# A change to a kernel

A Trainium2 kernel in raw Bass. Each change is traced through the code before it is run; then its result is given, and at the end why.

## The inputs

The reference program's inputs, by name, type and shape:

~~~text
x: float32 [8, 256, 128]
ctx_1024: float32 [8, 64, 128]
mask_SxS2_if1: int32 [256, 64]
mask_BxS2_bk0: bool [8, 64]
L0_xattn_w_sim: float32 [384]
L0_xattn_b_sim: float32 [1]
L0_xattn_W_qv: float32 [512, 128]
L0_xattn_b_qv: float32 [128]
L0_ffn_gate_w: float32 [128, 8]
L0_ffn_gate_b: float32 [8]
L0_ffn_w1: float32 [8, 128, 512]
L0_ffn_b1: float32 [8, 512]
L0_ffn_w2: float32 [8, 512, 128]
L0_ffn_b2: float32 [8, 128]
L1_xattn_Wq: float32 [128, 128]
L1_xattn_bq: float32 [128]
L1_xattn_Wk: float32 [128, 128]
L1_xattn_bk: float32 [128]
L1_xattn_Wv: float32 [128, 128]
L1_xattn_bv: float32 [128]
L1_xattn_Wo: float32 [128, 128]
L1_xattn_bo: float32 [128]
L1_ffn_bn_gamma: float32 [128]
L1_ffn_bn_beta: float32 [128]
L1_ffn_w_q: float32 [2048, 128]
L1_ffn_keys_p: float32 [8, 32, 2, 128]
L1_ffn_down: float32 [8192, 128]
L1_ffn_up: float32 [8192, 128]
L2_xattn_q_w: float32 [128, 128]
L2_xattn_q_b: float32 [128]
L2_xattn_kv_w: float32 [128, 256]
L2_xattn_kv_b: float32 [256]
L2_xattn_proj_w: float32 [128, 128]
L2_xattn_proj_b: float32 [128]
L2_ffn_router_w0: float32 [128, 32]
L2_ffn_wg0: float32 [32, 128, 64]
L2_ffn_wu0: float32 [32, 128, 64]
L2_ffn_wd0: float32 [32, 64, 128]
L2_ffn_router_w1: float32 [128, 32]
L2_ffn_wg1: float32 [32, 128, 64]
L2_ffn_wu1: float32 [32, 128, 64]
L2_ffn_wd1: float32 [32, 64, 128]
L3_xattn_Wq: float32 [128, 1024]
L3_xattn_bq: float32 [1024]
L3_xattn_Wk: float32 [128, 1024]
L3_xattn_bk: float32 [1024]
L3_xattn_Wv: float32 [128, 1024]
L3_xattn_bv: float32 [1024]
L3_xattn_Wo: float32 [1024, 128]
L3_xattn_bo: float32 [128]
L3_xattn_ln_gamma: float32 [128]
L3_xattn_ln_beta: float32 [128]
L3_ffn_gate_w: float32 [64, 128]
L3_ffn_gate_bias: float32 [64]
L3_ffn_We_gate: float32 [64, 128, 64]
L3_ffn_We_up: float32 [64, 128, 64]
L3_ffn_We_down: float32 [64, 64, 128]
L3_ffn_Ws_gate: float32 [128, 64]
L3_ffn_Ws_up: float32 [128, 64]
L3_ffn_Ws_down: float32 [64, 128]
~~~

## The kernel

This version passes the check below. Parts that the changes do not touch are left out, as marked.

~~~python
from contextlib import ExitStack
import concourse.bass as bass
from concourse import mybir
F32 = mybir.dt.float32
F32R = mybir.dt.float32r
BF16 = mybir.dt.bfloat16
I32 = mybir.dt.int32
U32 = mybir.dt.uint32
U8 = mybir.dt.uint8
ALU = mybir.AluOpType
ACT = mybir.ActivationFunctionType
AX = mybir.AxisListType
P = 128
D = 128
B, S, C = 8, 256, 64
T = B * S
NT = T // P
BLK = 512
NB = T // BLK
TPB = BLK // P
H = 16
HC = H * C
# ... lines 23 to 25 left out
E0, F0, K0 = 8, 512, 4
E2, E3, FH = 32, 64, 64
# ... lines 28 to 31 left out
class Tally:
    def __init__(self, eng, sem):
        self.eng, self.sem, self.n = eng, sem, 0
    def mark(self, ins):
        ins.then_inc(self.sem, 1)
# ... lines 37 to 40 left out
    def settle(self, ins):
        self.mark(ins)
        self.wait()
# ... lines 44 to 48 left out
def known(n, least):
    return not isinstance(n, int) or n >= least
# ... lines 51 to 64 left out
COLS = {}
# ... lines 66 to 76 left out
class Core:
# ... lines 78 to 84 left out
        self.X = sb("X", [P, NT, D])
        self.XN = sb("XN", [P, NT, D])
        self.XT = sb("XT", [P, T])
# ... lines 88 to 95 left out
        self.head16 = sb("head16", [P, H])
        self.head2 = sb("head2", [P, 2])
        self.iota = sb("iota", [P, E2])
        self.before = sb("before", [P, G3 * G3])
        self.gates = sb("gates", [P, 2 * E2 + E3])
        self.eps = sb("eps", [P, 1])
        self.cols = sb("cols", [P, NCOLS])
        self.rows = sb("rows", [P, NROWS])
        self.ctxT = sb("ctxT", [P, B * C])
        self.stats = sb("stats", [P, NT, 6])
        self.mom = sb("mom", [P, 8, NT])
        self.region = {"RA": self.RA, "RB": self.RB, "RC": self.RC, "XT": self.XT}
        self.PS = ctx.enter_context(nc.psum_tensor("PS", [P, 8, BLK], F32))
# ... lines 109 to 111 left out
    def sem(self, name):
        self.own_sems.append(self.nc.alloc_semaphore(name=name))
        return self.own_sems[-1]
# ... lines 115 to 120 left out
    def col(self, name, k=0):
        at, _ = COLS[name]
        return self.cols[:, at + k:at + k + 1]
# ... lines 124 to 131 left out
class Norm:
    def __init__(self, k, name, src, turn=True, counted=False):
        self.k, self.src, self.turn = k, src, turn
        self.counted = counted
        self.var_ready = k.sem(f"{name}_var_ready")
        self.std_ready = k.sem(f"{name}_std_ready")
        self.xn_ready = k.sem(f"{name}_xn_ready")
        self.xt_turned = k.sem(f"{name}_xt_turned")
# ... lines 140 to 158 stand in the diff
                own.mark(dve.bn_stats(st[:, i * 4 + r, :], nm.src[:, i * 4 + r, :]))
        own.leave(NT // 4)
    if not nm.counted:
        own.wait()
    own.mark(dve.tensor_tensor(mean2, st[:, :, 1], st[:, :, 4], ALU.add))
    own.mark(dve.tensor_tensor(dif, st[:, :, 1], st[:, :, 4], ALU.subtract))
    own.settle(dve.tensor_tensor(m2, st[:, :, 2], st[:, :, 5], ALU.add))
    own.mark(dve.tensor_scalar(mean, mean2, 0.5, None, ALU.mult))
    own.settle(dve.scalar_tensor_tensor(difsq, dif, D / 4.0, dif, ALU.mult, ALU.mult))
    dve.tensor_tensor(var, difsq, m2, ALU.add).then_inc(nm.var_ready, 1)
    dve.wait_ge(nm.std_ready, 1)
    own.settle(dve.reciprocal(rstd, std))
    for t in range(NT):
        dve.tensor_scalar(k.XN[:, t, :], nm.src[:, t, :], mean[:, t:t + 1], rstd[:, t:t + 1],
                          ALU.subtract, ALU.mult).then_inc(nm.xn_ready, 1)
def norm_scalar(act, k, nm, between=None):
    act.wait_ge(nm.var_ready, 1)
    act.activation(k.mom[:, 6, :], k.mom[:, 4, :], ACT.Sqrt, bias=k.eps[:, 0:1],
                   scale=1.0 / D).then_inc(nm.std_ready, 1)
    if nm.turn:
        for b in range(NB):
# ... lines 180 to 182 left out
            act.activation(k.XT[:, bass.ts(b, BLK)], k.PS[:, b, :], ACT.Copy).then_inc(nm.xt_ready, 1)
def norm_tensor(pe, k, nm, between=None):
    for t in range(NT):
        pe.wait_ge(nm.xn_ready, t + 1)
        mm = pe.transpose(k.PS[:, t // TPB, bass.ts(t % TPB, P)], k.XN[:, t, :], k.identf[:])
# ... lines 188 to 191 left out
def setup(k):
    nc, dram = k.nc, k.dram
    k.made, k.zeroed = k.lasting_sem("constants_made"), k.lasting_sem("zeroed")
    k.x_loaded = [k.lasting_sem(f"x_loaded{q}") for q in range(NB)]
# ... lines 196 to 213 left out
    with nc.Block() as block:
        @block.sync
        def _(sp):
            xv = dram["x"].rearrange("(t p) d -> p t d", p=P)
            for q in range(NB):
                sp.dma_start(k.X[:, 4 * q:4 * q + 4, :], xv[:, 4 * q:4 * q + 4, :]).then_inc(k.x_loaded[q], 16)
# ... lines 220 to 225 left out
def loads(sp, k):
    dram = k.dram
    sp.dma_start(k.ctxT[:], dram["ctxT"]).then_inc(k.ctx_loaded, 16)
    sp.dma_start(k.cols[:], dram["cols"]).then_inc(k.small_loaded, 16)
    sp.dma_start(k.rows[:], dram["rows"].broadcast_to([P, NROWS])).then_inc(k.small_loaded, 16)
    sp.dma_start(k.gates[:, 0:2 * E2], dram["router2"]).then_inc(k.small_loaded, 16)
    sp.dma_start(k.gates[:, 2 * E2:], dram["gw3"]).then_inc(k.small_loaded, 16)
# ... lines 233 to 247 left out
def fills(dve, k):
    dve.memset(k.eps[:], EPS).then_inc(k.zeroed, 1)
    dve.memset(k.head16[:], 1.0).then_inc(k.zeroed, 1)
# ... lines 251 to 257 left out
def constants(pool, k, own):
# ... lines 259 to 261 left out
    own.settle(pool.affine_select(out=k.identb[:], in_=k.identb[:], compare_op=ALU.not_equal, fill=1.0, base=0,
                                  pattern=[[-1, P]], channel_multiplier=1))
    pool.wait_ge(k.zeroed, 5)
    own.settle(pool.affine_select(out=k.head16[:], in_=k.head16[:], compare_op=ALU.is_ge, fill=0.0, base=0,
                                  pattern=[[-(P // H), H]], channel_multiplier=1))
    own.settle(pool.affine_select(out=k.head16[:], in_=k.head16[:], compare_op=ALU.is_ge, fill=0.0,
                                  base=P // H - 1, pattern=[[P // H, H]], channel_multiplier=-1))
    own.settle(pool.memset(k.head2[0:64, 0:1], 1.0))
    own.settle(pool.memset(k.head2[64:P, 1:2], 1.0))
    own.settle(pool.memset(k.before[:], 1.0))
    own.settle(pool.affine_select(out=k.before[:], in_=k.before[:], compare_op=ALU.is_gt, fill=0.0, base=0,
                                  pattern=[[1, G3], [-1, G3]], channel_multiplier=0))
    for part in range(PARTS):
        own.settle(pool.affine_select(out=k.pair_sel[:], in_=k.pair_sel[:], compare_op=ALU.not_equal,
                                      fill=1.0, base=-part * E2, pattern=[[-2, PAIRS], [-1, 2], [0, FH]],
                                      channel_multiplier=1))
        own.settle(pool.affine_select(out=k.one_sel[:], in_=k.one_sel[:], compare_op=ALU.not_equal,
                                      fill=1.0, base=-part * E0, pattern=[[-1, E0], [0, P]],
                                      channel_multiplier=1))
def similarity_attention(k):
    nc, PS, RB = k.nc, k.PS, k.RB
    nm = Norm(k, "l0x", k.X)
    vec, gps = k.sem("l0x_vector"), k.sem("l0x_gpsimd")
    w_ready, sim_ready = k.sem("l0x_w_ready"), k.sem("l0x_sim_ready")
    max_ready, shifted, exped = k.sem("l0x_max_ready"), k.sem("l0x_shifted"), k.sem("l0x_exped")
    a_ready, at_turned, at_ready = k.sem("l0x_a_ready"), k.sem("l0x_at_turned"), k.sem("l0x_at_ready")
    mt_ready, bshift, bexp = k.sem("l0x_mt_ready"), k.sem("l0x_bshift"), k.sem("l0x_bexp")
# ... lines 289 to 295 stand in the diff
    w14 = RB[:, 3328:4352].rearrange("p (b n) -> p b n", b=B)
    AT = RB[0:C, 4352:6400]
# ... lines 298 to 302 left out
    batt = k.RW[0:B, 64:64 + S]
# ... lines 304 to 309 left out
    SIM, MT, BC, HC = 4, 6, 6, 7
    sim_ps = PS[:, SIM:SIM + 2, :].rearrange("p a (t c) -> p (a t) c", c=C)
    q2 = qmax.rearrange("p (b j) -> p j b", j=2)
    with nc.Block() as block:
# ... lines 314 to 317 left out
        def _(pool):
# ... lines 319 to 323 left out
            pool.tensor_tensor(k.X[:], k.X[:], over(k.row("b_qv"), 1, NT), ALU.add).then_inc(biased, 1)
        @block.vector
        def _(dve):
# ... lines 327 to 333 left out
            dve.tensor_scalar(w2b, ones, k.col("w_sim", 1), None, ALU.mult).then_inc(w_ready, 1)
            dve.wait_ge(sim_ready, 1)
            own.settle(dve.tensor_scalar(sim, sim_ps, k.row("b_sim"), None, ALU.add))
            dve.tensor_reduce(qmax, sim, AX.X, ALU.max).then_inc(max_ready, 1)
            dve.wait_ge(max_ready, 1)
            dve.tensor_tensor(sim, sim, over(qmax, 2, C), ALU.subtract).then_inc(shifted, 1)
            dve.wait_ge(mt_ready, 1)
            own.settle(dve.tensor_reduce(bmax, PS[0:B, MT, 0:S], AX.X, ALU.max))
            dve.tensor_scalar(batt, PS[0:B, MT, 0:S], bmax, None, ALU.subtract).then_inc(bshift, 1)
            dve.wait_ge(exped, 1)
            own.settle(dve.tensor_reduce(qsum, sim, AX.X, ALU.add))
# ... lines 345 to 354 left out
            for b in range(B):
                ins = dve.scalar_tensor_tensor(w14[:, b, :], k.Wqv[:, 3, :], hc[:, b:b + 1], k.Wqv[:, 0, :],
                                               ALU.mult, ALU.add)
            ins.then_inc(w14_ready, 1)
            for q in range(NB):
                dve.wait_ge(hq_done, q + 1)
# ... lines 361 to 370 stand in the diff
            norm_scalar(act, k, nm)
            act.wait_ge(shifted, 1)
# ... lines 373 to 376 left out
            for q in range(NB):
                act.activation(AT[:, bass.ts(q, BLK)], PS[0:C, q, :], ACT.Copy).then_inc(at_ready, 1)
            for q in range(NB):
# ... lines 380 to 383 left out
        def _(pe):
            norm_tensor(pe, k, nm)
            pe.wait_ge(w_ready, 1)
            pe.wait_ge(nm.xt_ready, NB)
            for t in range(NT):
                b = t // 2
                pe.matmul(sim_ps[:, t, :], k.XT[:, bass.ts(t, P)], R[:, bass.ts(b, C)], start=True, stop=False)
# ... lines 391 to 411 left out
            for b in range(B):
                pe.wait_ge(at_ready, NB)
# ... lines 414 to 418 left out
            pe.wait_ge(hq_ready, NB)
            for t in range(NT):
# ... lines 421 to 424 left out
                if t % TPB == TPB - 1:
                    mm.then_inc(out_done, 1)
# ... lines 427 to 460 left out
class Experts:
    GATE, UP, SPREAD, ACC, TURN = 0, 2, 4, 6, 7
    def __init__(self, k, name, passes, func, rests, need):
        self.k, self.passes, self.func = k, passes, func
# ... lines 465 to 473 left out
        self.hidden_ready = k.sem(f"{name}_hidden_ready")
        self.down_done = k.sem(f"{name}_down_done")
# ... lines 476 to 482 stand in the diff
        self.OT = k.RW[:, bass.ts(3, BLK)]
        self.lag = 3
# ... lines 485 to 487 left out
        for c in range(self.K):
            slot = c % 4 if c < self.even else 4
            self.HID.append(k.RW[:, bass.ts(4 + c % 2, BLK)])
            self.HIGH.append(high[:, bass.ts(slot, BLK)])
            self.REST.append(rest[:, bass.ts(slot, BLK)])
        self.no, self.last, n = [], {}, -1
        for c, st in enumerate(passes[0]):
            n += st.spread is not None and st.fresh
            self.no.append(n)
            if st.spread is not None:
                self.last[n] = c
        self.KS = n + 1
    def vector_rests(self, dve, nm):
        at = self.need[0] - 1
        self.rests.vector(dve, 0, at)
        dve.wait_ge(nm.xt_ready, NB)
# ... lines 504 to 521 left out
    def blocks(self, eng, block):
        for g, steps in enumerate(self.passes):
            before = self.passes[max(g - 1, 0)]
# ... lines 525 to 527 left out
def wait_user(eng, sem, count):
    if count is not None:
        eng.wait_ge(sem, count)
def experts_tensor(pe, e, WT, extra=None):
    k, K, PS = e.k, e.K, e.k.PS
# ... lines 533 to 537 left out
    def turn():
# ... lines 539 to 541 left out
    def block(j, i, g, steps, before):
# ... lines 543 to 545 left out
        for c, st in enumerate(steps):
            wait_user(pe, e.acted, e.bank_user(j, c))
            if st.rows < P:
                pe.sem_inc(e.paced, 1)
            product3(pe, PS[0:st.rows, e.GATE + c % 2, :], st.gate, x, True, True).then_inc(e.gate_ready, 1)
            if st.up is not None:
                wait_user(pe, e.multiplied, e.bank_user(j, c))
                if st.rows < P:
                    pe.sem_inc(e.paced, 1)
                product3(pe, PS[0:st.rows, e.UP + c % 2, :], st.up, x, True, True).then_inc(e.up_ready, 1)
            if st.spread is not None and st.fresh:
# ... lines 557 to 559 left out
                if e.spread_user(j, n) is not None and sel.shape[0] <= 32:
                    pe.sem_inc(e.paced, 1)
                pe.matmul(PS[:, e.SPREAD + n % 2, :], sel, WT[:, group, bass.ts(i, BLK)], start=True,
                          stop=True).then_inc(e.spread_ready, 1)
            if c >= e.lag:
                if c == e.lag and known(j, 1):
                    pe.wait_ge(e.acc_read, j)
                if c == e.lag and extra is not None:
                    pe.sem_inc(e.paced, 1)
                    extra(pe, i)
                down(j, c - e.lag, steps[c - e.lag])
            elif known(j, 1):
                down(j - 1, K - e.lag + c, before[K - e.lag + c])
            if c == e.lag + 1 and known(j, 1):
                turn()
    e.blocks(pe, block)
    last = len(e.passes) * NB - 1
    for c in range(K - e.lag, K):
        down(last, c, e.passes[-1][c])
    pe.wait_ge(e.acc_read, last + 1)
    turn()
def experts_scalar(act, e):
    PS, K = e.k.PS, e.K
    def copy_sum(blocks):
        act.wait_ge(e.down_done, blocks * K)
        act.activation(e.OT, PS[:, e.ACC, :], ACT.Copy).then_inc(e.acc_read, 1)
    def block(j, i, g, steps, before):
        for c, st in enumerate(steps):
# ... lines 588 to 591 left out
            if c == e.lag and known(j, 1):
                copy_sum(j)
# ... lines 594 to 600 stand in the diff
        dve.wait_ge(e.weighted, j * K + c + 1)
        wait_user(dve, e.down_done, e.slot_user(j, c))
        dve.tensor_copy(place(e.HIGH, c, st), place(e.HID, c, st)).then_inc(e.rounded, 1)
    def round_before(j, c, steps, before):
        if c >= 1:
            round_hidden(j, c - 1, steps[c - 1])
        elif known(j, 1):
            round_hidden(j - 1, K - 1, before[K - 1])
    def add_sum(block, i):
# ... lines 610 to 615 stand in the diff
            rows = slice(0, st.rows)
            a = e.A[c % 2][rows, :]
            if st.up is None:
                round_before(j, c, steps, before)
            dve.wait_ge(e.acted, m + 1)
            if st.up is not None:
                dve.wait_ge(e.up_ready, m + 1)
                if known(j, 1) or c >= 1:
                    dve.wait_ge(e.weighted, m)
                dve.tensor_tensor(e.M[rows, :], a, PS[rows, e.UP + c % 2, :], ALU.mult).then_inc(e.multiplied, 1)
                round_before(j, c, steps, before)
                dve.wait_ge(e.multiplied, m + 1)
                a = e.M[rows, :]
            wait_user(dve, e.hidden_ready, e.bank_user(j, c))
            hid = place(e.HID, c, st)
            if st.spread is None:
                dve.tensor_copy(hid, a).then_inc(e.weighted, 1)
            else:
                dve.wait_ge(e.spread_ready, j * e.KS + e.no[c] + 1)
# ... lines 635 to 644 stand in the diff
            pool.wait_ge(e.rounded, j * e.K + c + 1)
            wait_user(pool, e.down_done, e.slot_user(j, c))
            hid, high, rest = (slots[c][0:st.rows, :] for slots in (e.HID, e.HIGH, e.REST))
            pool.tensor_tensor(rest, hid, high, ALU.subtract).then_inc(e.hidden_ready, 1)
    e.blocks(pool, block)
class Route:
    LOGITS = 4
    def __init__(self, k, name, experts, groups):
        self.k, self.E, self.G, self.R = k, experts, groups, NT * groups
        n = NT * groups * experts
        RB = k.RB
        self.rows = lambda at: RB[:, at:at + n].rearrange("p (r e) -> p r e", e=experts)
        self.L, self.W, self.T1, self.T2 = (self.rows(at) for at in (0, 1024, 2048, 3072))
        self.parts = RB[:, 4096:4096 + n * PARTS // 2].bitcast(BF16).rearrange(
            "p (r a e) -> p r a e", a=PARTS, e=experts)
        self.top = RB[:, 5632:5632 + 8 * self.R].rearrange("p (r j) -> p r j", j=8)
        self.at = RB[:, 5888:5888 + 8 * self.R].bitcast(U32).rearrange("p (r j) -> p r j", j=8)
        self.z = RB[:, 6144:6144 + self.R]
        self.rz = RB[:, 6208:6208 + self.R]
        self.WT = RB[0:PARTS * experts, 6272:6272 + groups * T // 2].bitcast(BF16).rearrange(
            "p (g t) -> p g t", g=groups)
        self.WT32 = RB[0:experts, 8320:8320 + T]
        self.logits_ready = k.sem(f"{name}_logits_ready")
        self.shifted = k.sem(f"{name}_route_shifted")
        self.exped = k.sem(f"{name}_route_exped")
        self.parts_ready = k.sem(f"{name}_parts_ready")
        self.parts_turned = k.sem(f"{name}_parts_turned")
        self.wt_ready = k.sem(f"{name}_wt_ready")
        self.logits = k.PS[:, self.LOGITS:self.LOGITS + 2, :].rearrange("p a f -> p (a f)")[:, 0:n]
        self.NWT = 2 * groups
def route_logits(pe, k, r, nm, gate):
    pe.wait_ge(nm.xt_ready, NB)
    w = r.G * r.E
    for t in range(NT):
        mm = pe.matmul(r.logits[:, bass.ts(t, w)], k.XT[:, bass.ts(t, P)], gate, start=True, stop=True)
    mm.then_inc(r.logits_ready, 1)
def route_top2(dve, k, r, own, bias, renormalise):
# ... lines 682 to 690 left out
    dve.tensor_tensor(r.W, r.L, r.top[:, :, 0:1].broadcast_to([P, r.R, r.E]), ALU.subtract).then_inc(r.shifted, 1)
# ... lines 692 to 715 left out
def route_exp(act, r):
    act.wait_ge(r.shifted, 1)
    act.activation(r.W, r.W, ACT.Exp).then_inc(r.exped, 1)
def route_turn(pe, k, r, whole=False):
# ... lines 720 to 725 left out
    if whole:
        for t in range(NT):
            mm = pe.transpose(k.PS[0:r.E, 4 + t // TPB, bass.ts(t % TPB, P)], r.W[:, t, :], k.identf[:])
    mm.then_inc(r.parts_turned, 1)
def route_store(act, k, r, whole=False):
# ... lines 731 to 734 left out
            act.activation(r.WT[:, g, bass.ts(h, T // 2)], k.PB[0:n, 2 * g + h, :], ACT.Copy).then_inc(r.wt_ready, 1)
    if whole:
# ... lines 737 to 743 stand in the diff
    w1, w2, w2_last = (part[1:] for part in rests.parts[:3])
    chunk = lambda pair, c: tuple(a[:, bass.ts(c, P)] for a in pair)
    last = fit // P
    steps = [Step(chunk(w1, c), None, chunk(w2, c) if c < last else chunk(w2_last, c - last),
                  bias=k.col("b1_0", c), spread=(k.one_sel[:, c // K0, :], 0), fresh=(c % K0 == 0))
             for c in range(E0 * K0)]
    ex = Experts(k, "l0f", [steps], ACT.Gelu, rests, [4])
    vec = k.sem("l0f_vector")
    def bias2(pe, i):
        pe.matmul(k.PS[:, ex.ACC, :], k.b2_0, r.WT32[:, bass.ts(i, BLK)], start=True, stop=False)
    with k.nc.Block() as block:
        @block.gpsimd
        def _(pool):
            k.clear_last(pool)
            ex.rests.gpsimd(pool)
            experts_gpsimd(pool, ex)
        @block.vector
        def _(dve):
# ... lines 762 to 764 left out
            ex.vector_rests(dve, nm)
            route_top2(dve, k, r, own, k.row("gate_b"), renormalise=True)
            experts_vector(dve, ex)
        @block.scalar
        def _(act):
            norm_scalar(act, k, nm)
            route_exp(act, r)
            ex.rests.scalar(act, r.logits_ready, ex.need[0] - 1)
            route_store(act, k, r, whole=True)
            experts_scalar(act, ex)
        @block.tensor
        def _(pe):
# ... lines 777 to 779 left out
            route_turn(pe, k, r, whole=True)
            pe.wait_ge(r.wt_ready, r.NWT + NB)
# ... lines 782 to 788 stand in the diff
        self.head_mask, self.QT, self.VT = head_mask, QT, VT
# ... lines 790 to 801 stand in the diff
    out_ready, out_added, biased = s("out_ready"), s("out_added"), s("biased")
    NC, HPC = hd.chunks, H // hd.chunks
    Kall = k.RB[:, 0:8192].rearrange("p (b h c) -> p b h c", b=B, h=H)
    Kflat = k.RB[:, 0:8192].rearrange("p (b n) -> p b n", b=B)
    VW = k.RB[:, 8192:16384].rearrange("p (b c n) -> p b c n", b=B, n=D)
    VWflat = k.RB[:, 8192:16384].rearrange("p (b n) -> p b n", b=B)
    SS = hd.spare + [k.RW[:, bass.ts(r, HC)] for r in range(2)]
# ... lines 809 to 811 left out
    top, tot, rec = ([small[:, at + H * r:at + H * (r + 1)] for r in range(4)] for at in (512, 576, 640))
    PTB, OUT, Q = 4, 6, 7
# ... lines 814 to 816 left out
    masked_bk = small[:, 704:704 + H]
    key_jobs = [(c, range(HPC)) for c in range(NC)] if NC > 1 else [(0, range(0, H // 2)), (0, range(H // 2, H))]
    key_bank = lambda n: PS[:, n % 2, :].rearrange("p (b c) -> p b c", b=B)
    JOBS = max(1, NC // 2)
    CPJ = NC // JOBS
    with nc.Block() as block:
        if before is not None:
# ... lines 824 to 827 left out
        def _(dve):
            own = Tally(dve, vec)
            dve.tensor_tensor(masked_bk.rearrange("p (n h) -> p n h", n=NC), over(hd.bk_all, 2, HPC),
                              over(hd.head_mask, 1, NC), ALU.mult).then_inc(bk_masked, 1)
            norm_vector(dve, k, nm, own)
            for n, (c, heads) in enumerate(key_jobs):
                if n % 2 == 0:
                    dve.wait_ge(k_ready, n + 1)
                    for h in heads:
                        ins = dve.tensor_scalar(Kall[:, :, c * HPC + h, :], key_bank(n), hd.bk(c),
                                                hd.head_mask[:, h:h + 1], ALU.add, ALU.mult)
                    ins.then_inc(k_masked[0], 1)
            def add_out(n):
                dve.wait_ge(out_ready, n + 1)
                x = target[:, n, :]
                dve.tensor_tensor(x, x, PS[:, OUT, 0:D], ALU.add).then_inc(out_added, 1)
            def total(n, r):
                dve.wait_ge(exped, n + 1)
                own.settle(dve.tensor_reduce(tot[r], SS[r].rearrange("p (h c) -> p h c", c=C), AX.X, ALU.add))
                dve.reciprocal(rec[r], tot[r]).then_inc(summed, 1)
            def step(n, r):
                dve.wait_ge(score_ready, n + 1)
                if isinstance(n, int) and n == 2:
                    dve.wait_ge(vw_ready, B)
                if known(n, 4):
                    dve.wait_ge(p_turned, n - 3)
                sv = score[r % 2].rearrange("p (h c) -> p h c", c=C)
                own.settle(dve.tensor_reduce(top[r], sv, AX.X, ALU.max))
                dve.tensor_tensor(SS[r].rearrange("p (h c) -> p h c", c=C), sv, over(top[r], 2, C),
                                  ALU.subtract).then_inc(shifted, 1)
                if known(n, 1):
                    total(n - 1, (r - 1) % 4)
                if isinstance(n, int) and n == 3:
# ... lines 861 to 866 stand in the diff
                own.enter(i - 1, 8)
                for r in range(4):
                    step(i * 4 + r, r)
            own.leave(NT // 4 - 1)
# ... lines 871 to 876 stand in the diff
        def _(act):
            for c in range(NC):
                act.wait_ge(v_ready, c + 1)
                act.activation(hd.VT[:, c, :], PS[:, 6 + c % 2, :], ACT.Identity, bias=hd.bv(c)).then_inc(v_biased, 1)
# ... lines 881 to 887 left out
            for n, (c, heads) in enumerate(key_jobs):
                if n % 2:
                    act.wait_ge(k_ready, n + 1)
                    for h in heads:
                        at = c * HPC + h
                        ins = act.activation(Kall[:, :, at, :], key_bank(n), ACT.Identity,
                                             bias=masked_bk[:, at:at + 1], scale=hd.head_mask[:, h:h + 1])
# ... lines 895 to 904 stand in the diff
                act.wait_ge(shifted, n + 1)
                act.activation(SS[r], SS[r], ACT.Exp, scale=hd.scale).then_inc(exped, 1)
            def step(n, r, ahead):
                if not isinstance(n, int) or n + 2 < NT:
                    exp(n + 2, (r + 2) % 4)
                act.wait_ge(p_turned, n + 1)
                if known(n, 1):
                    act.wait_ge(out_ready, n)
                act.activation(PT, turn_ps, ACT.Copy).then_inc(p_stored, 1)
                for b, slot, j in ahead:
# ... lines 915 to 921 stand in the diff
            if after:
                after.scalar(act)
        @block.gpsimd
        def _(pool):
            k.clear_last(pool)
            pool.wait_ge(v_biased, NC)
            def spread_values(b, r):
                if known(b, 2):
                    pool.wait_ge(vw_ready, b - 1)
                if NC == 1:
                    v = over(hd.VT[:, 0, bass.ts(b, C)], 1, H)
                    m = over(hd.head_mask, 2, C)
                    o = VM[r].rearrange("p (h c) -> p h c", c=C)
                else:
                    v = over(hd.VT[:, :, bass.ts(b, C)], 2, HPC)
                    m = over(over(hd.head_mask, 1, NC), 3, C)
# ... lines 938 to 941 left out
            if after:
                pool.wait_ge(nm.xt_turned, NB)
            pool.tensor_tensor(target[:], target[:], over(k.row(bias_row), 1, NT), ALU.add).then_inc(biased, 1)
# ... lines 945 to 952 left out
        def _(pe):
            for sm, n in weights_loaded:
                pe.wait_ge(sm, n)
            for c in range(NC):
                if c >= 2:
                    pe.wait_ge(v_biased, c - 1)
                pe.matmul(PS[:, 6 + c % 2, :], hd.wv(c), k.ctxT[:], start=True, stop=True).then_inc(v_ready, 1)
            pe.wait_ge(v_biased, NC)
            def value_products(b, r):
                pe.wait_ge(v_spread, b + 1)
                if known(b, 2):
                    pe.wait_ge(vw_stored, b - 1)
                for c in range(8):
                    mm = pe.matmul(vw_ps[r][:, bass.ts(c, D)], VM[r][:, bass.ts(c, P)], hd.wo(c),
# ... lines 967 to 972 left out
            for n, (c, heads) in enumerate(key_jobs):
                if n >= 2:
                    pe.wait_ge(k_masked[n % 2], n // 2)
                pe.matmul(PS[:, n % 2, :], hd.wk(c), k.ctxT[:], start=True, stop=True).then_inc(k_ready, 1)
            for b in range(6, B):
                value_products(b, b % 2)
            pe.wait_ge(vw_stored, B)
# ... lines 980 to 989 stand in the diff
                pe.wait_ge(q_stored, (b + 1) * JOBS)
                q = lambda c, slot=r // 2: hd.QT[slot][:, c, bass.ts(r % 2, P)]
                to = score[r % 2]
                if known(n, 2):
                    pe.wait_ge(shifted, n - 1)
                masked = hd.mask is not None
                if NC == 1:
                    for half in range(2):
                        mm = pe.matmul(to[:, bass.ts(half, BLK)], q(0), Kflat[:, b, bass.ts(half, BLK)],
                                       start=True, stop=not masked)
                        if masked:
                            m = hd.mask[:, r % 2, :] if hd.per_tile else hd.mask[:, b, :]
                            mm = pe.matmul(to[:, bass.ts(half, BLK)].rearrange("p (h c) -> p h c", c=C),
                                           k.identb[:], over(m, 1, H // 2), start=False, stop=True)
# ... lines 1004 to 1007 left out
            def turn(n, r):
                pe.wait_ge(normed, n + 1)
                if known(n, 1):
# ... lines 1011 to 1014 left out
            def output(n, b):
                pe.wait_ge(p_stored, n + 1)
                if known(n, 1):
                    pe.wait_ge(out_added, n)
                for c in range(8):
                    mm = pe.matmul(PS[:, OUT, 0:D], PT[:, bass.ts(c, P)], VW[:, b, c, :], start=(c == 0), stop=(c == 7))
                mm.then_inc(out_ready, 1)
            def step(n, r, ahead):
                if not isinstance(n, int) or n + 2 < NT:
                    scores(n + 2, step.b0 + (r + 2) // 2, (r + 2) % 4)
                turn(n, r)
                ahead = list(ahead)
                if ahead:
                    make_q(*ahead[0])
                if known(n, 1):
# ... lines 1030 to 1040 stand in the diff
    def ahead(b, r):
        share = range(0, (jobs + 1) // 2) if r % 2 == 0 else range((jobs + 1) // 2, jobs)
        return [(b + 2 + r // 2, r // 2, j) for j in share]
    for n in range(4):
        step.b0 = 0
        step(n, n, ahead(0, n))
    with eng.Fori(1, NT // 4 - 1) as i:
        step.b0 = i * 2
        for r in range(4):
            step(i * 4 + r, r, ahead(i * 2, r))
# ... lines 1051 to 1053 left out
def narrow_attention(k, n, wa, mask, per_tile, before=None):
    place = k.RW[:, 3 * HC:3 * HC + 512]
    QT = [place[:, bass.ts(r, S)].rearrange("p (c q) -> p c q", c=1) for r in range(2)]
    VT = k.RW[:, 2 * HC:2 * HC + B * C].rearrange("p (c n) -> p c n", c=1)
# ... lines 1058 to 1070 stand in the diff
    z_ready, z_stored = s("z_ready"), s("z_stored")
    xb_ready, s_ready, s_stored, top_done = s("xb_ready"), s("s_ready"), s("s_stored"), s("top_done")
    a_pool, a_vector, sig_ready, g_ready, g_turned = s("a_pool"), s("a_vector"), s("sig_ready"), s("g_ready"), s("g_turned")
    m_ready, out_ready, out_added = s("m_ready"), s("out_ready"), s("out_added")
# ... lines 1075 to 1087 left out
    bn = k.stats[:].rearrange("p t s -> p (t s)")
    mv, bstd, brstd, scale, shift, tmp = (k.mom[:, j, 0:2] for j in range(6))
    OUT, SP, Z, WF = 6, 7, 6, 7
# ... lines 1091 to 1097 left out
    with nc.Block() as block:
        @block.vector
        def _(dve):
# ... lines 1101 to 1111 left out
            dve.tensor_tensor(shift[:, 0:1], k.col("beta"), tmp[:, 0:1], ALU.subtract).then_inc(bn_ready, 1)
            def picks(n, r):
                dve.wait_ge(s_stored, n + 1)
                dve.sem_inc(paced, 1)
# ... lines 1116 to 1120 left out
                dve.sem_inc(paced, 1)
# ... lines 1122 to 1124 left out
                for h in range(ON_POOL, NH):
                    if known(n, 1):
                        dve.wait_ge(g_turned, n * NH)
                    dve.tensor_tensor(*pair_scores(r, h), ALU.add).then_inc(a_vector, 1)
# ... lines 1129 to 1135 left out
            def add_out(n):
                dve.wait_ge(out_ready, n + 1)
                dve.tensor_tensor(k.X[:, n, :], k.X[:, n, :], PS[:, OUT, 0:D], ALU.add).then_inc(out_added, 1)
# ... lines 1139 to 1213 left out
        def _(pool):
            k.clear_last(pool)
            def step(n, t, q):
                r = t % 2
                pool.wait_ge(s_stored, n + 1)
                for h in range(ON_POOL):
                    if known(n, 1):
                        pool.wait_ge(g_turned, (n - 1) * NH + h + 1)
                    pool.tensor_tensor(*pair_scores(r, h), ALU.add).then_inc(a_pool, 1)
            run_tiles(pool, step)
        @block.tensor
        def _(pe):
# ... lines 1226 to 1231 left out
            pe.wait_ge(nm.xt_ready, NB)
# ... lines 1233 to 1242 left out
            def turn(n, r, h):
# ... lines 1244 to 1249 left out
            def output(n, r):
                pe.wait_ge(m_ready, n + 1)
                if known(n, 1):
                    pe.wait_ge(out_added, n)
# ... lines 1254 to 1256 left out
            def step(n, t, q):
                r = t % 2
                last = isinstance(n, int) and n + TPB >= NT
                if not isinstance(n, int) or n + 1 < NT:
                    halves(n + 1, 1 - r, 8 * NB if last else n * 2 + 8)
                if not last:
                    if known(n, 2):
                        pe.wait_ge(out_added, n - 1)
                    project(n * 2 + 8, 2 * t, q + 1)
                for h in range(4):
                    turn(n, r, h)
                if not last:
                    pe.wait_ge(s_stored, n + 2)
                    project(n * 2 + 9, 2 * t + 1, q + 1)
                for h in range(4, NH):
                    turn(n, r, h)
                if not last:
                    pe.wait_ge(z_stored, n * 2 + 10)
                if known(n, 1):
# ... lines 1276 to 1282 left out
def attention_2(k):
    def load(sp):
        sp.wait_ge(k.l0f_loaded, 64)
        for g in range(2):
            for n, m in enumerate("gud"):
                sp.dma_start(k.RA[:, 6144 * g + 2048 * n:6144 * g + 2048 * (n + 1)],
# ... lines 1289 to 1295 stand in the diff
    passes = []
    for g in range(2):
        w = [tuple(a[:, bass.ts(m, n)] for a in rests.parts[2 * g][1:]) for m in range(3)]
        chunk = lambda pair, c: tuple(a[:, bass.ts(c, P)] for a in pair)
        passes.append([Step(chunk(w[0], c), chunk(w[1], c), chunk(w[2], c), spread=(k.pair_sel[:, c, :], g))
                       for c in range(PAIRS)])
    ex = Experts(k, "l2f", passes, ACT.Silu, rests, [2, 3])
    vec = k.sem("l2f_vector")
    with k.nc.Block() as block:
        @block.sync
        def _(sp):
            sp.wait_ge(k.l2f_loaded, 96)
            sp.wait_ge(ex.acc_read, NB)
# ... lines 1309 to 1311 left out
        def _(pool):
            k.clear_last(pool)
            ex.rests.gpsimd(pool)
            experts_gpsimd(pool, ex)
        @block.vector
        def _(dve):
# ... lines 1318 to 1320 left out
            ex.vector_rests(dve, nm)
            route_top2(dve, k, r, own, None, renormalise=False)
            experts_vector(dve, ex)
        @block.scalar
        def _(act):
            norm_scalar(act, k, nm)
            route_exp(act, r)
            ex.rests.scalar(act, r.logits_ready, ex.need[0] - 1)
            route_store(act, k, r)
            experts_scalar(act, ex)
        @block.tensor
        def _(pe):
            norm_tensor(pe, k, nm)
            route_logits(pe, k, r, nm, k.gates[:, 0:2 * E2])
            route_turn(pe, k, r)
            pe.wait_ge(r.wt_ready, r.NWT)
# ... lines 1337 to 1343 stand in the diff
        norm_vector(dve, k, self.nm, own)
        dve.wait_ge(self.nm.xn_ready, NT)
        own.settle(dve.tensor_tensor(k.XN[:], k.XN[:], over(k.row("ln_gamma"), 1, NT), ALU.mult))
        dve.wait_ge(self.shifted, 1)
        dve.tensor_tensor(k.X[:], k.X[:], k.XN[:], ALU.add)
    def scalar(self, act):
        norm_scalar(act, self.k, self.nm)
    def gpsimd(self, pool):
        k = self.k
        pool.tensor_tensor(k.X[:], k.X[:], over(k.row("ln_beta"), 1, NT), ALU.add).then_inc(self.shifted, 1)
def attention_3(k):
# ... lines 1355 to 1364 left out
    QT = [k.RA[:, bass.ts(2 + r, 2048)].rearrange("p (c q) -> p c q", c=8) for r in range(2)]
    VT = k.RA[:, 8192:12288].rearrange("p (c n) -> p c n", c=8)
# ... lines 1367 to 1373 stand in the diff
    full = lambda a: a.rearrange("p r e -> p (r e)")
    tokens = lambda a: full(a).rearrange("p (t e) -> p t e", e=E3)
# ... lines 1376 to 1378 left out
    best, count, second, other, total, rank, keep, low = (small[:, n, :] for n in range(8))
    pg = lambda a: a.rearrange("p (t g) -> p t g", g=G3)
    dve.wait_ge(r.exped, 1)
    own.settle(dve.tensor_tensor(tokens(r.L), tokens(r.W), over(k.row("gate_bias"), 1, NT), ALU.add))
    own.settle(dve.tensor_reduce(best, groups(r.L), AX.X, ALU.max))
    own.settle(dve.tensor_tensor(groups(r.T1), groups(r.L), over(best, 2, GE), ALU.is_equal))
    own.mark(dve.tensor_reduce(count, groups(r.T1), AX.X, ALU.add))
    own.settle(dve.scalar_tensor_tensor(full(r.T2), full(r.T1), FAR, full(r.L), ALU.mult, ALU.add))
    own.mark(dve.tensor_reduce(second, groups(r.T2), AX.X, ALU.max))
    own.settle(dve.tensor_scalar(other, count, 1.5, None, ALU.is_lt))
    own.settle(dve.scalar_tensor_tensor(other, other, FAR, best, ALU.mult, ALU.add))
    own.settle(dve.tensor_tensor(second, second, other, ALU.max))
    own.settle(dve.tensor_tensor(total, best, second, ALU.add))
# ... lines 1392 to 1394 left out
    own.settle(dve.tensor_tensor(full(r.T2).rearrange("p (t n) -> p t n", t=NT),
                                 full(r.T2).rearrange("p (t n) -> p t n", t=NT), over(k.before[:], 1, NT), ALU.mult))
# ... lines 1397 to 1415 left out
def grouped_experts(k):
    nm, r = Norm(k, "l3f", k.X), Route(k, "l3f", E2, 2)
# ... lines 1418 to 1428 left out
    ex = Experts(k, "l3f", [steps], ACT.Silu, rests, [6])
    vec = k.sem("l3f_vector")
    with k.nc.Block() as block:
# ... lines 1432 to 1435 left out
        def _(pool):
            k.clear_last(pool)
            ex.rests.gpsimd(pool)
            experts_gpsimd(pool, ex)
        @block.vector
        def _(dve):
            own = Tally(dve, vec)
            norm_vector(dve, k, nm, own)
            dve.wait_ge(k.l3f_loaded, 80)
# ... lines 1445 to 1451 stand in the diff
            act.wait_ge(r.logits_ready, 1)
            act.activation(r.W.rearrange("p r e -> p (r e)"), r.logits, ACT.Sigmoid).then_inc(r.exped, 1)
            ex.rests.scalar(act, r.logits_ready, ex.need[0] - 1)
            route_store(act, k, r)
            experts_scalar(act, ex)
        @block.tensor
        def _(pe):
            norm_tensor(pe, k, nm)
            route_logits(pe, k, r, nm, k.gates[:, 2 * E2:2 * E2 + E3])
            route_turn(pe, k, r)
            pe.wait_ge(r.wt_ready, r.NWT)
            experts_tensor(pe, ex, r.WT)
def store(k, out, src):
    done = k.lasting_sem("out_stored")
    with k.nc.Block() as block:
        @block.sync
        def _(sp):
            ov = out.rearrange("b (j p) d -> p (b j) d", p=P)
            for q in range(4):
                sp.dma_start(ov[:, 4 * q:4 * q + 4, :], src[:, 4 * q:4 * q + 4, :]).then_inc(done, 16)
# ... lines 1472 to 1481 left out
def layouts(v):
# ... lines 1483 to 1518 left out
    col = lambda z: z.reshape(-1, P).T
# ... lines 1520 to 1542 left out
~~~

## The check

Each version is built for the chip and then run in the instruction-level simulator with its race detector on. The run must end, and the outputs must be finite and agree with the reference within bounds. A version can fail by a data race, a semaphore race, a deadlock, NaN or inf, wrong values, a read of memory that it has not written, or a refusal by the build. The simulator fills memory that was never written with NaN and refuses most reads of bytes that still belong to an earlier tile.

## Change 1, to the kernel above

~~~diff
--- before.py
+++ after.py
@@ -140,19 +140,18 @@
         self.xt_ready = k.sem(f"{name}_xt_ready")
 def count_tile(dve, k, src, t, added, n, paced):
     dve.wait_ge(added, n)
-    dve.sem_inc(paced, 1)
+    if not isinstance(n, int):
+        dve.sem_inc(paced, 1)
     dve.bn_stats(k.stats[:, t, :], src[:, t, :])
 def norm_vector(dve, k, nm, own, loaded=None):
     st, mom = k.stats, k.mom
     mean2, dif, m2, difsq, var, mean, std, rstd = (mom[:, j, :] for j in range(8))
-    if nm.counted:
-        pass
-    elif loaded:
+    if loaded:
         for t in range(NT):
             if t % TPB == 0:
                 dve.wait_ge(loaded[t // TPB], 16)
             own.mark(dve.bn_stats(st[:, t, :], nm.src[:, t, :]))
-    else:
+    elif not nm.counted:
         with dve.Fori(0, NT // 4) as i:
             own.enter(i, 4)
             for r in range(4):
@@ -289,7 +288,7 @@
     batt_ready, bc_turned, bc_ready = k.sem("l0x_batt_ready"), k.sem("l0x_bc_turned"), k.sem("l0x_bc_ready")
     hc_done, w14_ready = k.sem("l0x_hc_done"), k.sem("l0x_w14_ready")
     hq_done, hq_ready, f3_ready = k.sem("l0x_hq_done"), k.sem("l0x_hq_ready"), k.sem("l0x_f3_ready")
-    out_done, biased = k.sem("l0x_out_done"), k.sem("l0x_biased")
+    out_done, biased, x_added = k.sem("l0x_out_done"), k.sem("l0x_biased"), k.sem("l0x_x_added")
     R = RB[:, 1536:2048]
     w2b = RB[:, 2048:2176]
     sim = RB[:, 2304:3328].rearrange("p (t c) -> p t c", t=NT)
@@ -361,10 +360,16 @@
                 dve.tensor_tensor(F3[:, bass.ts(q, BLK)], k.XT[:, bass.ts(q, BLK)], PS[:, q, :],
                                   ALU.mult).then_inc(f3_ready, 1)
             dve.wait_ge(biased, 1)
+            def count_block(q):
+                for t in range(TPB * q, TPB * (q + 1)):
+                    count_tile(dve, k, k.X, t, x_added, q + 1, None)
             for q in range(NB):
                 dve.wait_ge(out_done, q + 1)
                 xq = k.X[:, TPB * q:TPB * (q + 1), :].rearrange("p t d -> p (t d)")
-                dve.tensor_tensor(xq, xq, PS[:, 4 + q, :], ALU.add)
+                dve.tensor_tensor(xq, xq, PS[:, 4 + q, :], ALU.add).then_inc(x_added, 1)
+                if q >= 1:
+                    count_block(q - 1)
+            count_block(NB - 1)
             additive_masks(dve, k)
         @block.scalar
         def _(act):
@@ -476,7 +481,7 @@
         self.acc_read = k.sem(f"{name}_acc_read")
         self.out_turned = k.sem(f"{name}_out_turned")
         self.out_added = k.sem(f"{name}_out_added")
-        self.paced = k.sem(f"{name}_paced")
+        self.paced, self.paced_count = k.sem(f"{name}_paced"), k.sem(f"{name}_paced_count")
         self.K = len(passes[0])
         self.A = [k.RW[:, bass.ts(n, BLK)] for n in range(2)]
         self.M = k.RW[:, bass.ts(2, BLK)]
@@ -594,7 +599,7 @@
     act.preload_act_table(e.func)
     e.blocks(act, block)
     copy_sum(len(e.passes) * NB)
-def experts_vector(dve, e):
+def experts_vector(dve, e, count=True):
     k, PS, K = e.k, e.k.PS, e.K
     place = lambda slots, c, st: slots[c][0:st.rows, :]
     def round_hidden(j, c, st):
@@ -610,6 +615,10 @@
         dve.wait_ge(e.out_turned, block)
         x = k.X[:, bass.ts(i, TPB), :].rearrange("p t d -> p (t d)")
         dve.tensor_tensor(x, x, PS[:, e.TURN, :], ALU.add).then_inc(e.out_added, 1)
+    def count_block(blocks, i):
+        if count:
+            for r in range(TPB):
+                count_tile(dve, k, k.X, i * TPB + r, e.out_added, blocks, e.paced_count)
     def block(j, i, g, steps, before):
         for c, st in enumerate(steps):
             m = j * K + c
@@ -635,10 +644,13 @@
                 dve.tensor_tensor(hid, a, PS[:, e.SPREAD + e.no[c] % 2, :], ALU.mult).then_inc(e.weighted, 1)
             if c == e.lag + 2 and known(j, 1):
                 add_sum(j, (NB - 1) if isinstance(i, int) else i - 1)
+            if c == e.lag + 3 and g == len(e.passes) - 1 and not isinstance(i, int):
+                count_block(j, i - 1)
     e.blocks(dve, block)
     last = len(e.passes) * NB - 1
     round_hidden(last, K - 1, e.passes[-1][K - 1])
     add_sum(last + 1, NB - 1)
+    count_block(last + 1, NB - 1)
 def experts_gpsimd(pool, e):
     def block(j, i, g, steps, before):
         for c, st in enumerate(steps):
@@ -737,7 +749,7 @@
         for q in range(NB):
             act.activation(r.WT32[:, bass.ts(q, BLK)], k.PS[0:r.E, 4 + q, :], ACT.Copy).then_inc(r.wt_ready, 1)
 def gelu_experts(k):
-    nm, r = Norm(k, "l0f", k.X), Route(k, "l0f", E0, 1)
+    nm, r = Norm(k, "l0f", k.X, counted=True), Route(k, "l0f", E0, 1)
     n, fit = E0 * F0, (E0 - 1) * F0
     rests = Rests(k, "l0f", [("RA", 0, n, "RB", 10368, P), ("RA", n, fit, "RA", 8448, P),
                              ("RA", n + fit, F0, "RB", 14464, P), ("XT", 0, T, "XN", 0, P)])
@@ -782,7 +794,8 @@
             experts_tensor(pe, ex, r.WT, extra=bias2)
 class Heads:
     def __init__(self, name, chunks, wq, wk, wv, wo, bq, bk, bv, scale, head_mask, QT, VT,
-                 spare, bk_all, mask=None, per_tile=False):
+                 spare, bk_all, counted, mask=None, per_tile=False):
+        self.counted = counted
         self.name, self.chunks, self.spare, self.bk_all = name, chunks, spare, bk_all
         self.wq, self.wk, self.wv, self.wo = wq, wk, wv, wo
         self.bq, self.bk, self.bv, self.scale = bq, bk, bv, scale
@@ -790,12 +803,12 @@
         self.mask, self.per_tile = mask, per_tile
 def heads_attention(k, hd, bias_row, weights_loaded, before=None, after=None):
     nc, PS = k.nc, k.PS
-    nm = Norm(k, hd.name, k.X)
+    nm = Norm(k, hd.name, k.X, counted=hd.counted)
     target = k.XN if after else k.X
     s = lambda what: k.sem(f"{hd.name}_{what}")
     vec = s("vector")
     k_ready, v_ready, v_biased, bk_masked = s("k_ready"), s("v_ready"), s("v_biased"), s("bk_masked")
-    k_masked = s("k_masked_vector"), s("k_masked_scalar")
+    k_masked, paced = (s("k_masked_vector"), s("k_masked_scalar")), s("paced")
     v_spread, vw_ready, vw_stored = s("v_spread"), s("vw_ready"), s("vw_stored")
     q_ready, q_stored, score_ready, shifted = s("q_ready"), s("q_stored"), s("score_ready"), s("shifted")
     exped, summed, normed, p_turned, p_stored = s("exped"), s("summed"), s("normed"), s("p_turned"), s("p_stored")
@@ -861,6 +874,8 @@
                     dve.wait_ge(biased, 1)
                 if known(n, 3):
                     add_out(n - 3)
+                if known(n, 4):
+                    count_tile(dve, k, target, n - 4, out_added, n - 3, paced)
             for n in range(4):
                 step(n, n)
             with dve.Fori(1, NT // 4) as i:
@@ -871,6 +886,8 @@
             total(NT - 1, 3)
             for n in range(NT - 3, NT):
                 add_out(n)
+                count_tile(dve, k, target, n - 1, out_added, n, paced)
+            count_tile(dve, k, target, NT - 1, out_added, NT, paced)
             if after:
                 after.vector(dve, own, out_added)
         @block.scalar
@@ -895,10 +912,11 @@
                     ins.then_inc(k_masked[1], 1)
             store_vw(6)
             store_vw(7)
-            def store_q(b, slot, j):
+            def store_q(b, slot, j, ahead=False):
+                other = (b * JOBS + j) % 2 if ahead else 0
                 act.wait_ge(q_ready, b * JOBS + j + 1)
                 for c in range(CPJ):
-                    ins = act.activation(hd.QT[slot][:, j * CPJ + c, :], PS[:, Q, bass.ts(c, S)], ACT.Identity,
+                    ins = act.activation(hd.QT[slot][:, j * CPJ + c, :], PS[:, Q - other, bass.ts(c, S)], ACT.Identity,
                                          bias=hd.bq(j * CPJ + c))
                 ins.then_inc(q_stored, 1)
             def exp(n, r):
@@ -915,7 +933,7 @@
                     store_q(b, slot, j)
             for b in range(2):
                 for j in range(JOBS):
-                    store_q(b, b, j)
+                    store_q(b, b, j, ahead=True)
             exp(0, 0)
             exp(1, 1)
             attention_steps(act, step, JOBS)
@@ -980,10 +998,13 @@
             pe.wait_ge(nm.xt_ready, NB)
             for sm in k_masked:
                 pe.wait_ge(sm, len(key_jobs) // 2)
-            def make_q(b, slot, j):
-                pe.wait_ge(q_stored, b * JOBS + j)
+            def make_q(b, slot, j, ahead=False):
+                other = (b * JOBS + j) % 2 if ahead else 0
+                before = b * JOBS + j - (1 if ahead else 0)
+                if not ahead or before > 0:
+                    pe.wait_ge(q_stored, before)
                 for c in range(CPJ):
-                    mm = pe.matmul(PS[:, Q, bass.ts(c, S)], hd.wq(j * CPJ + c), k.XT[:, bass.ts(b, S)],
+                    mm = pe.matmul(PS[:, Q - other, bass.ts(c, S)], hd.wq(j * CPJ + c), k.XT[:, bass.ts(b, S)],
                                    start=True, stop=True)
                 mm.then_inc(q_ready, 1)
             def scores(n, b, r):
@@ -1030,11 +1051,12 @@
                     output(n - 1, step.b0 + (r - 1) // 2)
                 for job in ahead[1:]:
                     make_q(*job)
-            for b in range(2):
-                for j in range(JOBS):
-                    make_q(b, b, j)
+            for j in range(JOBS):
+                make_q(0, 0, j, ahead=True)
             scores(0, 0, 0)
             scores(1, 0, 1)
+            for j in range(JOBS):
+                make_q(1, 1, j, ahead=True)
             attention_steps(pe, step, JOBS)
             output(NT - 1, B - 1)
 def attention_steps(eng, step, jobs):
@@ -1058,13 +1080,13 @@
     spare = [k.XN[:, bass.ts(r, NT // 2), :].rearrange("p t d -> p (t d)") for r in range(2)]
     hd = Heads(f"l{n}x", 1, lambda c: wa[:, 0, :], lambda c: wa[:, 1, :], lambda c: wa[:, 2, :], lambda c: wa[:, 3, :],
                lambda c: k.col(f"bq{n}"), lambda c: k.col(f"bk{n}"), lambda c: k.col(f"bv{n}"),
-               (D // H) ** -0.5, k.head16[:], QT, VT, spare, k.col(f"bk{n}"), mask, per_tile)
+               (D // H) ** -0.5, k.head16[:], QT, VT, spare, k.col(f"bk{n}"), n == 1, mask, per_tile)
     heads_attention(k, hd, f"bo{n}", [(k.att_loaded, 64), (k.masks_made, 2)], before)
 def attention_1(k):
     narrow_attention(k, 1, k.Wa[0], k.mask1_add, True)
 def product_keys(k):
     nc, PS, RA, RB, RC = k.nc, k.PS, k.RA, k.RB, k.RC
-    nm = Norm(k, "l1f", k.X)
+    nm = Norm(k, "l1f", k.X, counted=True)
     s = lambda what: k.sem(f"l1f_{what}")
     vec, paced = s("vector"), s("paced")
     wf_ready, wf_stored, bn_var, bn_std, bn_ready = s("wf_ready"), s("wf_stored"), s("bn_var"), s("bn_std"), s("bn_ready")
@@ -1289,7 +1311,7 @@
                              k.dram[f"w{m}2_{g}"]).then_inc(k.l2f_loaded, 16)
     narrow_attention(k, 2, k.Wa[1], k.mask2_add, False, before=load)
 def silu_experts(k):
-    nm, r = Norm(k, "l2f", k.X), Route(k, "l2f", E2, 2)
+    nm, r = Norm(k, "l2f", k.X, counted=True), Route(k, "l2f", E2, 2)
     n = E2 * FH
     rests = Rests(k, "l2f", [("RA", 0, 3 * n, "RB", 8320, P), ("XT", 0, T, "XN", 0, P),
                              ("RA", 3 * n, 3 * n, "RC", 0, P)])
@@ -1337,7 +1359,7 @@
             experts_tensor(pe, ex, r.WT)
 class PostNorm:
     def __init__(self, k):
-        self.k, self.nm, self.shifted = k, Norm(k, "l3y", k.XN, turn=False), k.sem("l3y_shifted")
+        self.k, self.nm, self.shifted = k, Norm(k, "l3y", k.XN, turn=False, counted=True), k.sem("l3y_shifted")
     def vector(self, dve, own, out_added):
         k = self.k
         dve.wait_ge(out_added, NT)
@@ -1367,7 +1389,7 @@
     hd = Heads("l3x", 8, chunk(w[0]), chunk(w[1]), chunk(w[2]), chunk(w[3]),
                lambda c: k.col("bq3", c), lambda c: k.col("bk3", c), lambda c: k.col("bv3", c),
                64 ** -0.5, k.head2[:], QT, VT, w[1:3],
-               k.cols[:, COLS["bk3"][0]:COLS["bk3"][0] + 8])
+               k.cols[:, COLS["bk3"][0]:COLS["bk3"][0] + 8], counted=True)
     heads_attention(k, hd, "bo3", [(k.l3x_loaded, 64)], before=load, after=PostNorm(k))
 def route_grouped(dve, k, r, own):
     BIG = -FAR
@@ -1445,7 +1467,7 @@
             dve.wait_ge(k.l3d_loaded, 16)
             ex.vector_rests(dve, nm)
             route_grouped(dve, k, r, own)
-            experts_vector(dve, ex)
+            experts_vector(dve, ex, count=False)
         @block.scalar
         def _(act):
             norm_scalar(act, k, nm)
~~~

### Trace

1. The diff, hunk by hunk.
 - `count_tile`: `sem_inc(paced, 1)` now happens only when `n` is a loop value. It writes `k.stats[:, t, :]`.
 - `norm_vector`: the branches are reordered, and `counted` still skips the statistics pass.
 - `similarity_attention`: new semaphore `x_added`. `count_block` reads `k.X` and writes `k.stats`.
 - `Experts` and `experts_vector`: new semaphore `paced_count`. A count comes at `c == e.lag + 3` and another at the tail.
 - `Norm` gets `counted=True` for l0f, l1f, l2f, l3y and l3x, and for l1x through `n == 1`.
 - `heads_attention`: new semaphore `paced`, and `count_tile` on `target` in `step` and at the tail.
 - `make_q` and `store_q`: `ahead=True` alternates PSUM banks 7 and 6. The second batch of projections moves behind the first two scores.
 - `grouped_experts` passes `count=False`.

2. Pairing of producers and counted norms. similarity_attention feeds l0f, gelu_experts feeds l1x, and attention_1 feeds l1f. attention_2 feeds l2f, silu_experts feeds l3x, and attention_3 feeds l3y through XN. product_keys does not count, and l2x gets `n == 1` False. l3f is not counted, and it follows PostNorm's addition into X. No counted norm lacks a producer.

3. Similarity counts. For q=0 the add raises `x_added` to 1 and nothing is counted. For q=1 the add raises it to 2, then `count_block(0)` waits for 1 and reads tiles 0..3. For q=3 `count_block(2)` waits for 3. The tail counts tiles 12..15 after waiting for 4. `paced` is None, but `q + 1` is an int, so None is never used. Each read of X follows a wait on its add.

4. Expert counts. `add_sum(j, ...)` at c=5 raises `out_added` to j. `count_block(j, i - 1)` at c=6 waits for j, then reads the four tiles of block i-1. In the last pass, loop values i=1, 2, 3 cover blocks 0, 1, 2. The tail waits for `last + 1` and takes block 3. With two passes, static i=0 of the second pass adds block 3 of the first and is rightly not counted. K is 32 in l0f, so c=6 exists. The tail's `j` is a Python int, so it needs no paced increment. This closes on `count_tile`'s `dve.wait_ge(added, n)`. How `blocks` runs its loop is left out.

5. Head attention counts. `step` for n=4 runs `add_out(1)`, then `count_tile(..., n - 4, out_added, n - 3, paced)`: tile 0 after `out_added` 1. At n=10, tile 6 waits for 7. At n=15, tile 11 waits for 12. In the tail, n=13 gives tile 12 after 13, n=14 tile 13 after 14, and n=15 tile 14 after 15. The last call takes tile 15 after 16. All 16 rows are written once, each after its addition.

6. Does a new write to `k.stats` overtake the current norm's reads? In `norm_vector` the marked mean2 and dif are followed by `own.settle(dve.tensor_tensor(m2, st[:, :, 2], st[:, :, 5], ALU.add))`. That settles before any attention step, so these reads have finished.

7. Bank 6 for early queries, with JOBS=4. Jobs b=0, j=0..3 use banks 7, 6, 7, 6. For j=0, `before` is -1 and no wait is issued; for j=1 it is 0 and none is issued. Job j=2 reuses bank 7 after `q_stored` 1, which is job 0's store. Job j=3 waits for 2. Then b=1, j=0 waits for 3, so job 2 has left bank 7. The last, index 7, waits for 6 and reuses bank 6 after job 5. The scalar side computes the same `other`, so the banks agree.

8. With JOBS=1, b=0 takes bank 7 and b=1 takes bank 6, and neither needs a store wait. Earlier users of bank 6 were the value projections. They are finished by `pe.wait_ge(v_biased, NC)`, and `pe.wait_ge(vw_stored, B)` covers the value products.

9. Can `output(0)` write bank 6 (OUT) while an early query is still read there? It waits for `p_stored` 1. ScalarE issues that copy after every early `store_q`; the Trainium skill's PSUM page calls the ScalarE queue strict FIFO, and issue order alone would be thin. On the PE side, `make_q(2, 0, 0)` in step 0 has `ahead=False` and waits for `q_stored` 2*JOBS, which covers all early stores before `output(0)` in step 1. This closes.

10. Deadlock through the reordering? PE issues make_q for b=0, then `scores(0, 0, 0)` waits for `q_stored` JOBS. ScalarE's first JOBS stores need only `q_ready` up to JOBS. The scores need nothing from b=1, and `scores(1)` has no `shifted` wait because `known(1, 2)` is false. PE then makes b=1 and ScalarE, waiting for `q_ready` JOBS+1, proceeds. No cycle.

11. Who orders the bn_stats writes with the next norm's read of `st`? The previous form ran marked bn_stats and then `own.wait()`. The counted path skips it: `if not nm.counted: own.wait()`. `count_tile`'s `dve.bn_stats(k.stats[:, t, :], src[:, t, :])` carries no increment. For l0f, l1x, l1f, l2f and l3x the read is in a later `nc.Block()`, whose boundary separates the two on the usual reading.

12. l3y is different, since its producer and consumer share one block. The VectorE stream at the end of attention_3 is: `add_out(15)`; `count_tile(..., 14, out_added, 15)`; `count_tile(dve, k, target, NT - 1, out_added, NT, paced)`; then `after.vector(dve, own, out_added)`. The latter runs `dve.wait_ge(out_added, NT)` and `norm_vector`. With `counted=True` and no `loaded`, nothing is issued there before `dve.tensor_tensor(mean2, st[:, :, 1], st[:, :, 4], ALU.add)`.

13. Could `wait_ge(out_added, 16)` order it? Increment 16 comes from `add_out(15)`, which stands before bn_stats of tile 15. The wait can pass while that bn_stats is in flight. `paced` is not raised for an int, and the last `own` settle belongs to `total(NT - 1, 3)`, earlier still. No increment after bn_stats(15) is waited for before mean2 reads `st[:, 15, 1]` and `st[:, 15, 4]`.

14. Does one engine's order suffice? The Trainium skill's VectorE page says the DRAIN does not make a same-engine read after write safe, and that AWS's compiler treats one as needing a semaphore. The code agrees: `own.settle(...)` stands between dependent VectorE instructions, and `dve.wait_ge(max_ready, 1)` follows VectorE's own reduce. The dif and m2 instructions read the same row, and mean2 comes directly after the write. This read after write is unordered.

15. Weighing. Bank alternation, wait values, tile coverage and block order all close. The remaining fault is in PostNorm: bn_stats of tile 15 against the mean2 read of `k.stats`, on every schedule. The forecast is that the race detector reports a data race on stats in the last attention. The remaining doubt is whether it tracks this same-engine pair.

Verdict before the run: it fails with a data race (chance of passing: 10 in 100).

### Result

The version failed with a data race.

~~~text
RaceCondition: Single-core race (core 0)
READ(stats) without proper synchronization with prior op WRITE(stats) which is DVE instruction #1946, but this READ is only synchronized with DVE instructions through #1945.
Prior Instruction I-10805 : DVE BNStats wait:S[l3x_out_added]>=15 out=[dt.float32@stats_set+84:[[96, 128], [1, 6]]] in=[dt.float32@XN_set+1792:[[2048, 128], [1, 128]]] 
Current Instruction I-10809 : DVE TensorTensor wait:S[l3x_out_added]>=16 out=[dt.float32@mom_set:[[128, 128], [1, 16]]] in=[dt.float32@stats_set+1:[[96, 128], [6, 16]], dt.float32@stats_set+4:[[96, 128], [6, 16]]] op=AluOpType.add  update:S[l3x_vector]++1
~~~

## Trying a fix

Steps 12 to 14 found this fault. The write I-10805 at `stats_set+84` is tile 14, one before their tile 15; the read I-10809 is mean2. `l3x_out_added` at 16 covers only through #1945. A repair must await a completion after both writes.

~~~diff
--- before.py
+++ after.py
@@ -143,5 +143,5 @@
     if not isinstance(n, int):
         dve.sem_inc(paced, 1)
-    dve.bn_stats(k.stats[:, t, :], src[:, t, :])
+    return dve.bn_stats(k.stats[:, t, :], src[:, t, :])
 def norm_vector(dve, k, nm, own, loaded=None):
     st, mom = k.stats, k.mom
@@ -888,5 +888,5 @@
                 add_out(n)
                 count_tile(dve, k, target, n - 1, out_added, n, paced)
-            count_tile(dve, k, target, NT - 1, out_added, NT, paced)
+            own.settle(count_tile(dve, k, target, NT - 1, out_added, NT, paced))
             if after:
                 after.vector(dve, own, out_added)
~~~

The last `bn_stats` now raises `l3x_vector` and `own` waits for it before `after.vector`. VectorE completes in order, so this covers tile 14 and every earlier count as well. The tally gains one increment outside the loop, where `total(NT - 1, 3)` already settles, so its count should stay right. Attentions 1 and 2 gain the same harmless wait. The remaining risk is a later fault that this race hid in the post norm or the last experts. Chance of passing: 90 in 100.

The patched version passed the check.

The pass confirms that a settled increment on tile 15's statistics ends the race; the patched version was not run on a chip. It cures the fault and keeps the early statistics. In attentions 1 and 2 it adds an end wait that the trace's block-boundary reading makes unnecessary; no run tested them alone. That the tally "should stay right" rests on left-out lines of `Tally`. Settling the last count only when `after` is set would keep that wait out of attentions 1 and 2; this form was not run.

## Why change 1 failed

The rule comes from the message and from the Trainium skill's VectorE page: the DRAIN does not make a same-engine read after write safe. In the passing kernel the marked statistics and `own.wait()` protected this read.

That page says one intervening VectorE operation removes the staleness. This spares row 14, but nothing intervenes before mean2 reads row 15. A stale row 15 on a chip is therefore likely, though not run; the page's measurements do not include bn_stats.

The trace in hindsight. Steps 12 to 14 decided it: the wait for 16 is met by the addition, and the statistics raise no increment. Step 15 is false in narrowing the fault to "bn_stats of tile 15": tile 14's statistics also follow `add_out(15)`, and the message names that one. Step 13 likewise tested only "bn_stats(15)", although step 12 had listed both. Step 4's loop values rest on the left-out body of `blocks`, and step 11 rested on "the usual reading" of a block boundary; the pass of the patched version agrees with both in the simulator. The failing result settles the doubt whether same-engine pairs are tracked.

To carry over. When a producer's statistics are moved ahead of a consumer that then skips its own wait, check each consumer in the same block for an explicit drain after the last statistics write, or for a waited increment raised by that write itself or by a later compute instruction of the same engine, not by the addition before it.
